# A change to a kernel

A Trainium2 kernel in raw Bass for eight cores. Each change is traced through the code before it is run; then its result is given, and at the end why.

## The inputs

From the reference program:

~~~python
kernel_name = 'mk_seq_postln_d2_jaxref_r8_3ec474'
~~~

The reference program's inputs, by name, type and shape, before any split over the cores:

~~~text
L0_attn_x: float32 [2, 1024, 128]
L0_attn_Wq: float32 [128, 128]
L0_attn_Wk: float32 [128, 128]
L0_attn_Wv: float32 [128, 128]
L0_attn_Wo: float32 [128, 128]
L0_attn_bo: float32 [128]
L0_ffn_q_w: float32 [128, 128]
L0_ffn_q_b: float32 [128]
L0_ffn_k_w: float32 [128, 64]
L0_ffn_k_b: float32 [64]
L0_ffn_v_w: float32 [128, 64]
L0_ffn_v_b: float32 [64]
L0_ffn_o_w: float32 [128, 128]
L0_ffn_o_b: float32 [128]
L0_ffn_router_w: float32 [128, 8]
L0_ffn_router_b: float32 [8]
L0_ffn_w1: float32 [8, 128, 256]
L0_ffn_b1: float32 [8, 256]
L0_ffn_w2: float32 [8, 256, 128]
L0_ffn_b2: float32 [8, 128]
L1_attn_Wq: float32 [16, 128, 64]
L1_attn_Wk: float32 [16, 128, 64]
L1_attn_Wv: float32 [16, 128, 64]
L1_attn_proj_w: float32 [128, 1024]
L1_attn_proj_b: float32 [128]
L1_ffn_gate_w: float32 [14, 128]
L1_ffn_w1: float32 [14, 128, 256]
L1_ffn_b1: float32 [14, 256]
L1_ffn_w2: float32 [14, 256, 128]
L1_ffn_b2: float32 [14, 128]
~~~

## The kernel

This version passes the check below. Parts that the changes do not touch are left out, as marked.

~~~python
from contextlib import ExitStack, contextmanager
import concourse.bass as bass
from concourse import mybir
F32 = mybir.dt.float32
F32R = mybir.dt.float32r
BF16 = mybir.dt.bfloat16
ALU = mybir.AluOpType
ACT = mybir.ActivationFunctionType
AX = mybir.AxisListType
P = 128
D = 128
B, S = 2, 1024
CORES = 8
SHARE = CORES // B
OWN = S // SHARE
OC = OWN // P
H = 16
BANK = 512
CB = BANK // P
CH = S // P
NB = S // BANK
G = 4
HG = H // G
HD = D // H
MROW = 0
ONE = HD
E0, E1 = 8, 14
F = 256
FC = F // P
HS = 64
XP = S // H
NP = OWN // XP
EPS = 1e-5
BIG = 1e30
class Phase:
    def __init__(self, nc, tag):
        self.nc, self.tag, self.buffers, self.semaphores = nc, tag, ExitStack(), []
    def sb(self, name, shape, dt=F32):
        return self.buffers.enter_context(self.nc.sbuf_tensor(f"{self.tag}_{name}", shape, dt))
    def sem(self, name):
        self.semaphores.append(self.nc.alloc_semaphore(name=f"{self.tag}_{name}"))
        return self.semaphores[-1]
    @contextmanager
    def block(self):
        with self.buffers:
            with self.nc.Block() as block:
                yield block
            self.nc.clear_and_free_semaphores(self.semaphores)
            self.nc.all_engine_barrier()
class Banks:
    def __init__(self, ph, tensors):
        self.full = [ph.sem(f"bank{i}_full") for i in range(len(tensors))]
        self.free = [ph.sem(f"bank{i}_free") for i in range(len(tensors))]
        self.tensors = tensors
    def place(self, n):
        return n % len(self.tensors), n // len(self.tensors)
    def claim(self, pe, place):
        b, i = place
        if i:
            pe.wait_ge(self.free[b], i)
        return self.tensors[b]
    def filled(self, eng, place):
        b, i = place
        eng.wait_ge(self.full[b], i + 1)
        return self.tensors[b]
    def read(self, eng, place):
        b, i = place
        eng.wait_ge(self.free[b], i + 1)
class Kept:
    def __init__(self, nc, stack):
        def sb(name, shape, dt=F32):
            return stack.enter_context(nc.sbuf_tensor(name, shape, dt))
# ... lines 73 to 84 left out
        self.s_out = nc.alloc_semaphore(name="output_stored")
        self.s_ex1 = nc.alloc_semaphore(name="second_experts_loaded")
        self.psum = stack.enter_context(nc.psum_tensor("psum", [P, 8, BANK], F32))
    def bank(self, i):
        return self.psum[:, i, :]
    def keep_warm(self, pe, times, cols=BANK, bank=7):
        for _ in range(times):
            pe.matmul(self.bank(bank)[:, 0:cols], self.maskq[:, 0:P], self.maskq[:, 0:cols], start=True, stop=True)
    def fill(self, pe, times, w):
        for _ in range(times):
            pe.matmul(w[:, 0:BANK], self.maskq[:, 0:P], self.maskq[:], start=True, stop=True)
    def load_table(self, act, function, i=0):
        act.activation(self.table[:, i:i + 1], self.ident[:, 0:1], function)
class HeadBuffers:
    def __init__(self, nc, stack, later):
        def sb(name, shape, dt=F32):
            return stack.enter_context(nc.sbuf_tensor(name, shape, dt))
# ... lines 102 to 105 left out
        self.hb = [sb(f"hb{i}", [P, 2]) for i in range(2)]
# ... lines 107 to 110 left out
        self.sums = sb("sums_sb", [P, HG])
        self.pack = sb("pack_sb", [P, 32])
# ... lines 113 to 123 left out
class Load:
    def __init__(self, K, hb, t):
        self.K, self.hb, self.t = K, hb, t
    def place(self, ph):
        self.mf = ph.sb("mask", [P, P])
        self.s_id, self.s_w, self.s_m, self.s_pick, self.s_zero, self.s_clear, self.s_small = (ph.sem(x) for x in (
            "identity", "weights", "masks", "rounded_constants", "zeros", "mask_cleared", "constants"))
        self.s_x = [ph.sem(f"x{n}") for n in range(NB)]
        self.s_t, self.s_xt = ph.sem("transposed"), ph.sem("transposes_out")
    def sync(self, sp):
        K, hb, t = self.K, self.hb, self.t
# ... lines 135 to 142 left out
        for dst, src in small:
            sp.dma_start(dst, src).then_inc(self.s_small, 16)
        sp.wait_ge(self.s_small, 16 * len(small))
    def gpsimd(self, pool):
        pool.memset(self.hb.v[:], 0.0).then_inc(self.s_zero, 1)
# ... lines 148 to 152 left out
        K, hb = self.K, self.hb
# ... lines 154 to 157 left out
        pool.tensor_copy(K.maskq[:, BANK - P:], self.mf[:])
        pool.wait_ge(self.s_pick, 16 * len(rounded))
    def vector(self, dve):
        K, hb = self.K, self.hb
        dve.memset(K.maskq[:], 0.0).then_inc(self.s_clear, 1)
        dve.memset(hb.mz[:].bitcast(F32), 0.0)
        dve.memset(hb.rr[:].bitcast(F32), 0.0)
        for n in range(NB):
            dve.wait_ge(self.s_t, n + 1)
            dve.tensor_copy(hb.XT[:, BANK * n:BANK * n + BANK], K.bank(6 + n)).then_inc(self.s_xt, 1)
    def tensor(self, pe):
        K, hb = self.K, self.hb
        pe.wait_ge(self.s_clear, 1)
        K.keep_warm(pe, 7, BANK - P)
        pe.wait_ge(self.s_id, 16)
        for n in range(NB):
            pe.wait_ge(self.s_x[n], 16)
            for c in range(CB):
                last = pe.transpose(K.bank(6 + n)[:, P * c:P * c + P], hb.X[:, CB * n + c, :], K.ident[:])
            last.then_inc(self.s_t, 1)
        pe.wait_ge(self.s_w, 48)
def project_phase(nc, K, hb, tag, layer, queries, load=None):
    ph = Phase(nc, tag)
    banks = Banks(ph, [K.bank(i) for i in range(6)])
    s_hi = ph.sem("hi_made")
    nq = queries.shape[1]
    width = min(BANK, nq)
# ... lines 185 to 189 left out
    weights, bias, vb = hb.hw[layer], hb.hb[layer], hb.vb[layer]
    rounded = [sum(kind < 2 for kind, _, _ in units[:n + 1]) for n in range(len(units))]
    with ph.block() as block:
        if load:
# ... lines 194 to 196 left out
        def _(pe):
            if load:
                load.tensor(pe)
            for n, (kind, a, cols) in enumerate(units):
                w = banks.claim(pe, banks.place(n))
                if load:
                    pe.wait_ge(load.s_xt, a // BANK + 1)
                if kind < 2:
                    last = pe.matmul(w[:, 0:cols], weights[:, kind, :], (queries if kind else hb.XT)[:, a:a + cols],
                                     start=True, stop=True)
                else:
# ... lines 208 to 212 left out
        def _(act):
            if load:
                act.wait_ge(load.s_clear, 1)
                act.activation(K.table[:, 0:1], K.maskq[:, 0:1], ACT.Identity)
                act.wait_ge(load.s_w, 48)
            for n, (kind, a, cols) in enumerate(units):
                if kind < 2:
                    w = banks.filled(act, banks.place(n))
                    act.activation(hb.hi[kind][:, a:a + cols], w[:, 0:cols], ACT.Identity,
                                   bias=bias[:, kind:kind + 1]).then_inc(s_hi, 1)
        @block.vector
        def _(dve):
            if load:
                load.vector(dve)
                dve.wait_ge(load.s_w, 48)
                dve.wait_ge(load.s_zero, 1)
            for n, (kind, a, cols) in enumerate(units):
                w = banks.filled(dve, banks.place(n))
                if kind < 2:
# ... lines 232 to 234 left out
                else:
                    c = a // P
                    last = dve.tensor_tensor(
                        hb.v[:, c:c + CB].rearrange("p c g (j r) -> p c (g j) r", r=32)[:, :, :, 0:HD],
                        w.rearrange("p (c h r) -> p c h r", c=CB, r=HD),
                        vb[:].rearrange("p (h r) -> p h r", r=HD).unsqueeze(1).broadcast_to([P, CB, H, HD]), ALU.add)
                last.then_inc(banks.free[n % 6], 1)
class Job:
    def __init__(self, g, q0, qw, causal):
        self.g, self.q0, self.qw, self.causal = g, q0, qw, causal
        self.chunks = range((q0 + qw) // P if causal else CH)
        self.halves = range(2 if self.chunks[-1] >= CB else 1)
        self.tiles = [(c, j, n) for c in self.chunks for n in (BANK // self.width(c),)
                      for j in range(0, HG, n)]
        self.maxima = [(c, x, j, n) for x in self.halves for c in range(qw // P)
                       for n in (BANK // self.keys(c, x),) for j in range(0, HG, n)]
    def first(self, c):
        return max(0, P * c - self.q0) if self.causal else 0
    def width(self, c):
        return self.qw - self.first(c)
    def at(self, c, i):
        w = self.width(c)
        return slice(i * w, i * w + w)
    def ends_diagonal(self, i):
        c, j, heads = self.tiles[i]
        return self.causal and P * c >= self.q0 and j + heads == HG
    def keys(self, c, x):
        return min(BANK, self.q0 + P * c + P - BANK * x) if self.causal else BANK
    def diagonal(self, c, x):
        return self.causal and BANK * x + self.keys(c, x) == self.q0 + P * c + P
def attention_steps(jobs, late):
    timed, made, last = [], set(), len(jobs) - 1
    lagging = []
    for n in range(last + 1):
        job, done = jobs[n], 0
        total = sum((HG + HG) * job.width(c) for c in job.chunks)
        for c in job.chunks:
            for i, (chunk, _, heads) in enumerate(job.tiles):
                if chunk == c:
                    timed.append((n + done / total, ("score", n, i)))
                    done += heads * job.width(c)
            lagging.append(("weigh", n, c))
            if len(lagging) > LAG:
                timed.append((n + done / total, lagging.pop(0)))
                done += HG * job.width(c)
                if n and c == LAG - 1:
                    timed.append((n + done / total, ("out", n - 1, 0)))
    timed += [(last + 1.1, weigh) for weigh in lagging] + [(last + 1.5, ("out", last, 0))]
    for n, job in enumerate(jobs):
        count = len(job.maxima)
        timed += [(n - 1 + MAX_FROM + (MAX_TO - MAX_FROM) * (i + 0.5) / count, ("max", n, i)) for i in range(count)]
        timed.append((n - 1 + TOP_AT, ("top", n, 0)))
        for x in job.halves:
            if (job.g, x) not in made:
                made.add((job.g, x))
                timed.append((n - 2 + KEYS_AT + 0.1 * x, ("keys", job.g, x)))
        timed.append((n - 2 + KEYS_AT + 0.25, ("queries", n, 0)))
        if n <= last - late:
            timed += [(n + 2 + RECIPROCAL_AT, ("reciprocal", n, 0)), (n + INVERSE_AT, ("inverse", n, 0))]
        else:
            timed += [(n + at, (kind, n, 0)) for kind, at in (("sums", 1.6), ("spread", 1.7), ("pack", 1.8))]
    return [s for _, s in sorted(timed, key=lambda x: x[0])]
MAX_FROM, MAX_TO, TOP_AT, KEYS_AT, RECIPROCAL_AT, INVERSE_AT = -0.3, 0.7, 0.8, 0.0, 0.1, 2.6
LAG = 2
WORK_STEPS = ("max", "top", "keys", "queries", "inverse", "sums", "spread", "pack")
WORK, TILES = 4, 3
RING, OUTPUTS = 3, 4
def attention_phase(nc, K, hb, tag, jobs, scale, late, ahead=(), clear=False):
    ph = Phase(nc, tag)
    kpad, qp, v, rr = hb.kpad, hb.qp, hb.v, hb.rr
    widest = max(job.qw for job in jobs)
    kc = [ph.sb(f"kc{i}", [P, BANK], F32R) for i in range(2)]
    pr = [ph.sb(f"pr{i}", [P, HG, widest]) for i in range(RING)]
    mx = ph.sb("mx", [P, 2, CB, 2, HG])
    oe = [ph.sb(f"oe{i}", [P, widest]) for i in range(OUTPUTS)]
    inv = [ph.sb(f"inv{i}", [P, widest]) for i in range(2)]
    ct = [ph.sb(f"ct{i}", [P, widest]) for i in range(2)]
    dn = ph.sb("dn", [P, 2, 16])
    rd = ph.sb("rd", [P, 16])
    inverses = [ph.sb(f"inverses{i}", [P, CB * HG]) for i in range(2)]
    rh = ph.sb("rh", [P, 2, 16], F32R)
    banks = Banks(ph, [K.bank(i) for i in range(WORK)])
    tiles = [K.bank(WORK + i) for i in range(TILES)]
    o_ps = K.bank(WORK + TILES)
    s_step = ph.sem("vector_step")
    s_mx = ph.sem("half_maxima")
    s_st, s_p, s_pv, s_oe = (ph.sem(x) for x in ("scores", "exp_done", "weighed", "outputs_read"))
    s_dn, s_rd, s_rr, s_ct = (ph.sem(x) for x in (
        "denominators_spread", "reciprocals", "reciprocals_back", "context"))
    s_ctc = [ph.sem(f"context_packed{i}") for i in range(2)]
    s_ahead = ph.sem("ahead")
    steps, last = attention_steps(jobs, late), len(jobs) - 1
    work = {s: banks.place(n) for n, s in enumerate(s for s in steps if s[0] in WORK_STEPS)}
    tile_no = {s[1:]: n for n, s in enumerate(s for s in steps if s[0] == "score")}
    chunk_no = {s[1:]: n for n, s in enumerate(s for s in steps if s[0] == "weigh")}
    keys_no = {s[1:]: n for n, s in enumerate(s for s in steps if s[0] == "keys")}
    s_kd = [ph.sem(f"keys_padded{i}") for i in range(len(keys_no))]
    DIRECT = len(jobs[0].halves)
    selected = {(s[1], jobs[s[1]].tiles[s[2]][0]): at for at, s in enumerate(
        s for s in steps if s[0] == "score" and jobs[s[1]].ends_diagonal(s[2]))}
    s_sel, s_clear = ph.sem("masked"), ph.sem("planes_cleared")
    chunk_tiles = {}
    for (n, i), at in tile_no.items():
        chunk_tiles[n, jobs[n].tiles[i][0]] = at + 1
    with ph.block() as block:
        @block.sync
        def _(sp):
            for kind, n, i in steps:
                if kind == "keys" and keys_no[n, i] >= DIRECT:
                    at, a = keys_no[n, i], slice(BANK * i, BANK * i + BANK)
                    banks.read(sp, work[kind, n, i])
                    if clear:
                        sp.wait_ge(s_clear, at - DIRECT + 1)
                    for j in range(HG):
                        r = slice(32 * j, 32 * j + 32)
                        sp.dma_start(kpad[r, n, j, a].bitcast(F32), kc[at % 2][r, :].bitcast(F32)).then_inc(s_kd[at], 16)
                if kind == "out" and n <= last - late:
                    qw = jobs[n].qw
                    sp.wait_ge(s_oe, n + 1)
                    sp.dma_start(dn[:, n % 2, 0:qw // 32],
                                 oe[n % OUTPUTS][ONE::32, 0:qw].rearrange("j (a f) -> j a f", a=32)).then_inc(s_dn, 16)
                if kind == "reciprocal":
                    qw = jobs[n].qw
                    sp.wait_ge(s_rd, n + 1)
                    if n:
                        banks.read(sp, work["inverse", n - 1, 0])
                    for part in range(2):
                        sp.dma_start(rr[ONE + part::32, 0:qw].bitcast(F32).rearrange("j (a f) -> j a f", a=32),
                                     rh[:, part, 0:qw // 32].bitcast(F32)).then_inc(s_rr, 16)
                if kind == "out" and n == 0:
                    for dst, src in ahead:
                        sp.dma_start(dst, src).then_inc(s_ahead, 16)
                if kind == "inverse":
                    job = jobs[n]
                    sp.wait_ge(s_ct, n + 1)
                    for j in range(HG):
                        sp.dma_start(hb.ctc[HD * (HG * job.g + j):HD * (HG * job.g + j + 1), job.q0:job.q0 + job.qw],
                                     ct[n % 2][32 * j:32 * j + HD, 0:job.qw]).then_inc(s_ctc[n % 2], 16)
            for i in range(2):
                sp.wait_ge(s_ctc[i], 16 * HG * len(jobs[i:last - late + 1:2]))
            if ahead:
                sp.wait_ge(s_ahead, 16 * len(ahead))
        @block.gpsimd
        def _(pool):
            zero = pool.to_reg(0.0)
            if clear:
                for g, x in [k for k in keys_no if keys_no[k] >= DIRECT]:
                    pool.memset(kpad[:, g, :, BANK * x:BANK * x + BANK].bitcast(F32), 0.0).then_inc(s_clear, 1)
            for s in steps:
                kind, n, i = s
                if kind == "score" and jobs[n].ends_diagonal(i):
                    c = jobs[n].tiles[i][0]
                    x = pr[chunk_no[n, c] % RING][:, :, jobs[n].first(c):jobs[n].first(c) + P]
                    pool.wait_ge(s_p, chunk_tiles[n, c])
                    pool.affine_select(x, x, [[0, HG], [1, P]], ALU.is_ge, zero, base=0,
                                       channel_multiplier=-1).then_inc(s_sel, 1)
                if kind == "inverse":
                    job = jobs[n]
                    banks.read(pool, work[s])
                    if n >= 2:
                        pool.wait_ge(s_ctc[n % 2], 16 * HG * (n // 2))
                    pool.tensor_tensor(ct[n % 2][:, 0:job.qw], oe[n % OUTPUTS][:, 0:job.qw], inv[n % 2][:, 0:job.qw],
                                       ALU.mult).then_inc(s_ct, 1)
        @block.scalar
        def _(act):
            K.load_table(act, ACT.Exp)
            for s in steps:
                kind, n, i = s
                if kind == "keys":
                    at = keys_no[n, i]
                    if at == 0:
# ... lines 406 to 411 left out
                    elif at >= DIRECT:
# ... lines 413 to 415 left out
                        act.activation(kc[at % 2][:], w, ACT.Identity,
                                       bias=hb.onerow[:, HG:]).then_inc(banks.free[work[s][0]], 1)
                if kind in ("queries", "top"):
                    job, w = jobs[n], banks.filled(act, work[s])
                    act.activation(qp[:, job.g, job.q0:job.q0 + job.qw], w[:, 0:job.qw], ACT.Copy)\
                       .then_inc(banks.free[work[s][0]], 1)
                if kind == "score":
                    job = jobs[n]
                    c, j, heads = job.tiles[i]
                    at, a, w = tile_no[n, i], job.first(c), job.width(c)
                    act.wait_ge(s_st, at + 1)
                    if chunk_no[n, c] >= RING:
# ... lines 428 to 431 left out
                if kind == "out":
                    act.wait_ge(s_pv, chunk_no[n, jobs[n].chunks[-1]] + 1)
                    if n >= OUTPUTS:
                        act.wait_ge(s_ct, n - OUTPUTS + 1)
                    act.activation(oe[n % OUTPUTS][:, 0:jobs[n].qw], o_ps[:, 0:jobs[n].qw], ACT.Copy).then_inc(s_oe, 1)
                if kind == "pack":
                    job, w = jobs[n], banks.filled(act, work[s])
                    r = slice(32 * job.g, 32 * job.g + 32)
                    act.activation(hb.ctc[r, job.q0:job.q0 + job.qw], w[r, 0:job.qw], ACT.Copy)\
                       .then_inc(banks.free[work[s][0]], 1)
                if kind == "inverse":
                    w = banks.filled(act, work[s])
                    if n >= 2:
                        act.wait_ge(s_ct, n - 1)
                    act.activation(inv[n % 2][:, 0:jobs[n].qw], w[:, 0:jobs[n].qw], ACT.Copy)\
                       .then_inc(banks.free[work[s][0]], 1)
        @block.vector
        def _(dve):
            for s in steps:
                kind, n, i = s
                if kind == "keys" and 0 < keys_no[n, i] < DIRECT:
                    w, at = banks.filled(dve, work[s]), keys_no[n, i]
                    for j in range(HG):
# ... lines 455 to 457 left out
                    dve.sem_inc(banks.free[work[s][0]], 1)
                if kind == "sums":
                    w, cols = banks.filled(dve, work[s]), HG * (jobs[n].qw // P)
                    dve.reciprocal(inverses[n % 2][:, 0:cols], w[:, 0:cols]).then_inc(banks.free[work[s][0]], 1)
                if kind == "spread":
                    w, qw = banks.filled(dve, work[s]), jobs[n].qw
                    if n - 2 > last - late:
                        banks.filled(dve, work["pack", n - 2, 0])
                    elif n >= 2:
                        dve.wait_ge(s_ctc[n % 2], 16 * HG * (n // 2))
                    dve.tensor_tensor(ct[n % 2][:, 0:qw], oe[n % OUTPUTS][:, 0:qw], w[:, 0:qw], ALU.mult)\
                       .then_inc(banks.free[work[s][0]], 1)
                if kind == "max":
                    job = jobs[n]
                    c, x, j, heads = job.maxima[i]
                    w, keys = banks.filled(dve, work[s]), job.keys(c, x)
                    mz = hb.mz[:, n % 2]
                    if n >= 2 and i == 0:
                        banks.filled(dve, work["top", n - 2, 0])
                    dst = mx[:, n % 2, c, x, j:j + heads] if len(job.halves) == 2 else \
                        mz[:, c, 32 * j + MROW:32 * (j + heads):32]
                    if job.diagonal(c, x):
                        for h in range(heads):
                            last_read = dve.tensor_tensor_reduce(
                                w[:, keys * h:keys * h + keys], w[:, keys * h:keys * h + keys], K.maskq[:, BANK - keys:], -1.0, BIG,
                                ALU.add, ALU.min, dst[:, h:h + 1])
                    else:
                        last_read = dve.reduce_max(dst, w[:, 0:heads * keys].rearrange("p (j k) -> p j k", j=heads),
                                                   AX.X, negate=True)
                    last_read.then_inc(banks.free[work[s][0]], 1)
                    if len(job.halves) == 2 and i == len(job.maxima) - 1:
                        for unit in range(max(0, i - WORK + 1), i + 1):
                            banks.read(dve, work["max", n, unit])
                        dve.tensor_tensor(mz[:, 0:job.qw // P, MROW::32], mx[:, n % 2, 0:job.qw // P, 0, :],
                                          mx[:, n % 2, 0:job.qw // P, 1, :], ALU.min).then_inc(s_mx, 1)
                if kind == "reciprocal":
                    f = jobs[n].qw // 32
                    dve.wait_ge(s_dn, 16 * (n + 1))
                    dve.reciprocal(rd[:, 0:f], dn[:, n % 2, 0:f]).then_inc(s_step, 1)
                    if n:
                        dve.wait_ge(s_rr, 32 * n)
                    dve.wait_ge(s_step, 2 * n + 1)
                    dve.tensor_copy(rh[:, 0, 0:f], rd[:, 0:f]).then_inc(s_step, 1)
                    dve.wait_ge(s_step, 2 * n + 2)
                    dve.tensor_tensor(rh[:, 1, 0:f], rd[:, 0:f], rh[:, 0, 0:f].bitcast(F32), ALU.subtract)\
                       .then_inc(s_rd, 1)
        @block.tensor
        def _(pe):
            pairs = 0
            for s in steps:
                kind, n, i = s
                if kind == "keys":
                    w = banks.claim(pe, work[s])
                    pe.matmul(w, hb.pick[:, 0, n], hb.hi[0][:, BANK * i:BANK * i + BANK], start=True, stop=False)
                    pe.matmul(w, hb.pick[:, 1, n], hb.lo[0][:, BANK * i:BANK * i + BANK], start=False,
                              stop=True).then_inc(banks.full[work[s][0]], 1)
                if kind in ("queries", "top"):
                    job, w = jobs[n], banks.claim(pe, work[s])
                    a = slice(job.q0, job.q0 + job.qw)
                    if kind == "top" and len(job.halves) == 2:
                        pairs += 1
                        pe.wait_ge(s_mx, pairs)
                    elif kind == "top":
                        for unit in range(max(0, len(job.maxima) - WORK), len(job.maxima)):
                            banks.read(pe, work["max", n, unit])
                    pe.matmul(w[:, 0:job.qw], hb.pick[:, 2, job.g], hb.hi[1][:, a], start=True, stop=False)
                    last_pass = pe.matmul(w[:, 0:job.qw], hb.pick[:, 3, job.g], hb.lo[1][:, a], start=False,
                                          stop=kind == "queries")
                    if kind == "top":
                        for c in range(job.qw // P):
                            last_pass = pe.matmul(w[:, P * c:P * c + P], hb.mz[:, n % 2, c, :], K.identr[:], start=False,
                                                  stop=c == job.qw // P - 1)
                    last_pass.then_inc(banks.full[work[s][0]], 1)
                if kind == "max":
                    job = jobs[n]
                    c, x, j, heads = job.maxima[i]
                    w, keys = banks.claim(pe, work[s]), job.keys(c, x)
                    if n + i == 0:
                        K.keep_warm(pe, 14 if clear else 5)
                    if i == 0:
                        banks.read(pe, work["queries", n, 0])
                        for y in job.halves:
                            pe.wait_ge(s_kd[keys_no[job.g, y]], HG if keys_no[job.g, y] < DIRECT else 16 * HG)
                    for h in range(heads):
                        q = job.q0 + P * c
                        last = pe.matmul(w[:, keys * h:keys * h + keys], qp[:, job.g, q:q + P],
                                         kpad[:, job.g, j + h, BANK * x:BANK * x + keys], start=True, stop=True)
                    last.then_inc(banks.full[work[s][0]], 1)
                if kind == "score":
                    job = jobs[n]
                    c, j, heads = job.tiles[i]
                    at, a, w = tile_no[n, i], job.first(c), job.width(c)
                    if i == 0:
                        banks.read(pe, work["top", n, 0])
                    if at >= TILES:
                        pe.wait_ge(s_p, at - TILES + 1)
                    for h in range(heads):
                        last = pe.matmul(tiles[at % TILES][:, job.at(c, h)], kpad[:, job.g, j + h, P * c:P * c + P],
                                         qp[:, job.g, job.q0 + a:job.q0 + job.qw], start=True, stop=True)
                    last.then_inc(s_st, 1)
                if kind == "weigh":
                    job, c = jobs[n], i
                    a = job.first(c)
# ... lines 561 to 593 left out
                if kind == "inverse":
                    w = banks.claim(pe, work[s])
                    pe.wait_ge(s_rr, 32 * (n + 1))
                    pe.matmul(w[:, 0:jobs[n].qw], hb.sel[:], rr[:, 0:jobs[n].qw], start=True,
                              stop=True).then_inc(banks.full[work[s][0]], 1)
WARM = 14
def norm_phase(nc, K, tag, X, XT, add, hb=None, out=None, split=False, router=None):
    ph = Phase(nc, tag)
    chunks = X.shape[1]
# ... lines 603 to 619 left out
    with ph.block() as block:
        @block.sync
        def _(sp):
            if out is not None:
                ov = out.rearrange("(c p) d -> p c d", p=P)
                for n in range(nb):
                    sp.wait_ge(s_x, n + 1)
                    sp.dma_start(ov[:, cb * n:cb * n + cb, :], X[:, cb * n:cb * n + cb, :]).then_inc(K.s_out, 16)
                sp.wait_ge(K.s_out, 16 * nb)
        @block.gpsimd
        def _(pool):
            for n in range(nb):
                xs = X[:, cb * n:cb * n + cb, :]
                other = xs if add == "moe" else K.acc[:] if add == "clip" else bias.unsqueeze(1).broadcast_to([P, cb, D])
                pool.tensor_tensor(z[:, n], xs, other, ALU.add).then_inc(s_z, 1)
        @block.scalar
        def _(act):
            def evacuate(n):
                w = banks.filled(act, banks.place(n))
                a = slice(cols * n, cols * n + cols)
                last = act.activation(XT[:, a], w[:, 0:cols], ACT.Copy)
                if split:
                    last.then_inc(s_xt, 1)
                    last = act.activation(K.xh[:, a], w[:, 0:cols], ACT.Copy)
                    last.then_inc(s_xh, 1)
                    act.wait_ge(s_xh, n + 1)
                    act.sem_inc(banks.free[n % 2], 1)
                else:
                    last.then_inc(banks.free[n % 2], 1)
# ... lines 649 to 660 left out
            if add == "context":
                w = banks.filled(act, banks.place(nb))
                act.activation(K.xto[:], w[:, 0:OWN], ACT.Copy).then_inc(banks.free[nb % 2], 1)
        @block.vector
        def _(dve):
            steps = [0]
            def then(ins):
                steps[0] += 1
                ins.then_inc(s_v, 1)
                dve.wait_ge(s_v, steps[0])
# ... lines 671 to 743 left out
def route_phase(nc, K, hb, tag, rw):
    ph = Phase(nc, tag)
    mt = ph.sb("mt", [D, OWN])
    s_y, s_mt, s_xh = ph.sem("projected"), ph.sem("mt"), ph.sem("rounded")
    w = K.bank(0)[:, 0:OWN]
    with ph.block() as block:
        @block.tensor
        def _(pe):
            pe.matmul(w, hb.hw[1][:, 3, :], hb.ctc[:, 0:OWN], start=True, stop=True).then_inc(s_y, 1)
            K.keep_warm(pe, 8)
            pe.wait_ge(s_mt, 1)
            for c in range(OC):
                pe.matmul(K.bank(6)[:, P * c:P * c + rw.shape[1]], mt[:, P * c:P * c + P], rw[:], start=True, stop=True)
        @block.scalar
        def _(act):
            act.wait_ge(s_y, 1)
            act.activation(mt[:], w, ACT.Identity, bias=hb.ob[:]).then_inc(s_mt, 1)
            act.activation(K.xh[:], w, ACT.Identity, bias=hb.ob[:]).then_inc(s_xh, 1)
        @block.vector
        def _(dve):
            dve.wait_ge(s_mt, 1)
            dve.wait_ge(s_xh, 1)
            dve.tensor_tensor(K.xl[:], mt[:], K.xh[:].bitcast(F32), ALU.subtract)
class Experts:
    def __init__(self, nc, stack, tag, experts):
        def sb(name, shape, dt=F32):
            return stack.enter_context(nc.sbuf_tensor(f"{tag}_{name}", shape, dt))
        self.n = experts
        self.w1 = sb("w1", [D, experts, F])
        self.w2 = sb("w2", [P, experts, FC, D])
        self.b1 = sb("b1", [P, experts, FC])
        self.b2 = sb("b2", [P, D])
    def split_buffers(self, nc, stack):
        self.w1h, self.w1l = (stack.enter_context(nc.sbuf_tensor(f"w1{x}_{self.n}", [D, self.n, F], F32R)) for x in "hl")
    def loads(self, t, n):
        loads = [(self.b1[:], t[f"b1_{n}"]), (self.b2[:], t[f"b2_{n}"])]
        for e in range(self.n):
            loads += [(self.w1[:, e, :], t[f"w1_{n}"][e]),
                      (self.w2[:, e], t[f"w2_{n}"][e].rearrange("(c p) d -> p c d", p=P))]
        return loads
def experts_phase(nc, K, ex, tag, weights, floor, plus, ahead=(), later=(), split=False):
    ph = Phase(nc, tag)
    E = ex.n
# ... lines 787 to 799 left out
    s_comb, s_ct, s_ctr, s_b, s_acc = (ph.sem(x) for x in ("combine", "combine_t", "combine_t_read", "bias", "added"))
    s_g, s_dn, s_wh = ph.sem("gelu"), ph.sem("down"), ph.sem("w1_rounded")
    s_ahead = ph.sem("ahead")
    DOWN = len(down_ps)
    def over(x):
        return x.unsqueeze(2).broadcast_to([P, OC, E])
    with ph.block() as block:
        @block.sync
        def _(sp):
            for dst, src in ahead:
                sp.dma_start(dst, src).then_inc(s_ahead, 16)
            for dst, src in later:
                sp.dma_start(dst, src).then_inc(K.s_ex1, 16)
            if ahead:
                sp.wait_ge(s_ahead, 16 * len(ahead))
        @block.gpsimd
        def _(pool):
            pool.memset(comb[:], 0.0).then_inc(s_comb, 1)
            for e in range(0 if split else E):
                pool.wait_ge(s_wh, e + 1)
                pool.tensor_tensor(ex.w1l[:, e, :], ex.w1[:, e, :], ex.w1h[:, e, :].bitcast(F32),
                                   ALU.subtract).then_inc(s_ws, 1)
        @block.scalar
        def _(act):
# ... lines 824 to 829 left out
            for e in range(E):
                w = up_banks.filled(act, up_banks.place(e))
                if e >= 2:
                    act.wait_ge(s_dn, e - 1)
                for f in range(FC):
                    last = act.activation(hid[e % 2][:, f, :], w[:, OWN * f:OWN * f + OWN], ACT.Gelu,
# ... lines 836 to 839 left out
                if e == 1:
                    act.wait_ge(s_ct, 1)
                    act.activation(combt[:], K.bank(7)[:, 0:OWN].rearrange("p (c t) -> p c t", c=OC),
                                   ACT.Copy).then_inc(s_ctr, 1)
        @block.vector
        def _(dve):
            steps = [0]
            def then(ins):
                steps[0] += 1
                ins.then_inc(s_v, 1)
                dve.wait_ge(s_v, steps[0])
# ... lines 851 to 877 left out
            for e in range(E):
                dve.wait_ge(s_dn, e + 1)
                for c in range(OC):
                    dve.wait_ge(s_acc, OC * e + c + 1)
# ... lines 882 to 884 left out
        def _(pe):
            def up(e):
                if not split:
                    pe.wait_ge(s_ws, e + 1)
                w = up_banks.claim(pe, up_banks.place(e))
                for f in range(FC):
                    a, r = slice(P * f, P * f + P), slice(OWN * f, OWN * f + OWN)
                    pe.matmul(w[:, r], ex.w1h[:, e, a], K.xh[:], start=True, stop=False)
                    pe.matmul(w[:, r], ex.w1h[:, e, a], K.xl[:], start=False, stop=False)
                    last = pe.matmul(w[:, r], ex.w1l[:, e, a], K.xh[:], start=False, stop=True)
                last.then_inc(up_banks.full[e % 3], 1)
            def down(e):
                up_banks.read(pe, up_banks.place(e))
                pe.wait_ge(s_g, (FC - 1) * (e + 1))
                if e >= DOWN:
                    pe.wait_ge(s_acc, OC * (e - DOWN + 2))
                for c in range(OC):
                    for f in range(FC):
                        last = pe.matmul(down_ps[e % DOWN][:, P * c:P * c + P], hid[e % 2][:, f, P * c:P * c + P],
                                         ex.w2[:, e, f, :], start=(f == 0), stop=(f == FC - 1))
                last.then_inc(s_dn, 1)
            up(0)
            up(1)
            for e in range(E):
                if e < E - 2:
                    up(e + 2)
                if e == min(2, E - 1):
                    pe.wait_ge(s_comb, 2)
                    for c in range(OC):
                        last = pe.transpose(K.bank(7)[:, P * c:P * c + P], comb[:, c, :], K.ident[:])
                    last.then_inc(s_ct, 1)
                    pe.wait_ge(s_ctr, 1)
                    for c in range(OC):
# ... lines 918 to 920 left out
class RowWeights:
    def __init__(self, nc, stack):
        def sb(name, shape):
            return stack.enter_context(nc.sbuf_tensor(name, shape, F32))
        self.wq = sb("wq", [D, H * HS])
        self.wk = sb("wk", [D, H * HS])
        self.wv = sb("wv", [D, H * HS])
        self.pw = sb("pw", [P, H // 2, D])
ROW_TILES = [(c, x) for c in range(CH) for x in (1, 0) if x or c < CB]
ROW_MAXIMA = [(c, x) for c in range(CH - 1, -1, -1) for x in (0, 1) if c >= CB or not x]
ROW_PROJECTIONS = [(kind, h) for kind in "qkv" for h in range(2)]
ROW_WORK, ROW_SCORES = 4, 2
ROW_WORK_STEPS = ("project", "max", "top", "denominators", "out")
def row_tile(c, x):
    return max(BANK * x, P * c), BANK * x + BANK
def row_steps():
    timed, lagging = [], []
    for n in range(NP):
        done, total = 0, sum(4 * (S - P * c) for c in range(CH))
# ... lines 940 to 958 left out
ROW_LAG = 2
ROW_MAX_FROM, ROW_MAX_TO, ROW_TOP_AT = 0.05, 0.95, (0.99, 0.85)
ROW_DENOMINATORS_AT = (1.05, 1.4), (0.93, 1.4)
def rows_phase(nc, K, rw, tag, scale, spare, ex, loaded):
    ph = Phase(nc, tag)
# ... lines 964 to 973 left out
    on = [ph.sb(f"on{n}", [P, BANK]) for n in range(NP)]
    vd = [nc.dram_tensor(f"{tag}_values{i}", [P * H, HS], F32).ap() for i in range(OC)]
# ... lines 976 to 985 left out
    TILES, UNITS = len(ROW_TILES), len(ROW_MAXIMA)
    chunk_tiles = {c: i + 1 for i, (c, _) in enumerate(ROW_TILES)}
    def heads(x, rows, h, odd):
        return x[rows, :].rearrange("p (t i) -> p i t", i=H)[:, 8 * h + odd:8 * h + 8:2, :]
    with ph.block() as block:
# ... lines 991 to 1061 left out
        def _(dve):
            dve.wait_ge(s_const, 2)
            for s in steps:
# ... lines 1065 to 1075 left out
                if kind == "max":
# ... lines 1077 to 1088 left out
                    if (c, x) == (CB, 1):
                        banks.read(dve, work[s])
                        dve.tensor_tensor(mz[:, n % 2, CB:, HS], mx[:, n % 2, :, 0], mx[:, n % 2, :, 1],
                                          ALU.min).then_inc(s_mx, 1)
                if kind == "weigh" and i:
                    if i == 1:
# ... lines 1095 to 1099 left out
                if kind == "denominators":
# ... lines 1101 to 1103 left out
                    a = slice(BANK // 2 * i, BANK // 2 * i + BANK // 2)
                    dve.reciprocal(ri[:, a], w[:, 0:BANK // 2]).then_inc(banks.free[work[s][0]], 1)
                    if i:
                        for x in range(2):
# ... lines 1108 to 1114 left out
        def _(pe):
            for s in steps:
# ... lines 1117 to 1143 left out
                if kind == "top":
# ... lines 1145 to 1149 left out
                    else:
                        for unit in range(UNITS - ROW_WORK, UNITS):
                            banks.read(pe, work["max", n, unit])
                    for c in range(CB):
                        last = pe.matmul(w[:, P * c:P * c + P], mz[:, n % 2, CB * i + c, :], K.identr[:],
                                         start=True, stop=True)
                    last.then_inc(banks.full[work[s][0]], 1)
                if kind == "score":
                    c, x = ROW_TILES[i]
                    a, b = row_tile(c, x)
                    at, pair, s0 = TILES * n + i, n // 2, S * (n % 2)
                    if i < 2:
                        pe.wait_ge(s_kb, 16 * (pair + 1))
                        pe.wait_ge(s_one, pair + 1)
                        banks.read(pe, work["top", n, x])
                    if at >= ROW_SCORES:
                        pe.wait_ge(s_p, at - ROW_SCORES + 1)
                    w = tiles[at % ROW_SCORES]
                    pe.matmul(w[:, 0:b - a], ka[pair][:, s0 + P * c:s0 + P * c + P], qa[pair][:, s0 + a:s0 + b],
                              start=True, stop=False)
                    pe.matmul(w[:, 0:b - a], kb[pair][0:HS + 1, s0 + P * c:s0 + P * c + P],
                              qb[pair][0:HS + 1, s0 + a:s0 + b], start=False, stop=True).then_inc(s_st, 1)
                if kind == "weigh":
                    pe.wait_ge(s_sel, CH * n + i + 1)
                    if i == 0:
# ... lines 1175 to 1192 left out
                    last.then_inc(banks.full[work[s][0]], 1)
                if kind == "out":
                    w = banks.claim(pe, work[s])
                    if n == OC - 1:
                        K.keep_warm(pe, 12, bank=ROW_WORK)
                    pe.wait_ge(s_on, 2 * n + 2)
                    for e in range(H // 2):
                        for m in range(2):
                            last = pe.matmul(w[HS * m:HS * m + HS, 0:D], on[2 * n + m][:, e::H // 2], rw.pw[:, e, :],
                                             start=(e == 0), stop=(e == H // 2 - 1))
                    last.then_inc(banks.full[work[s][0]], 1)
def build(nc, t):
    with ExitStack() as stack:
        K = Kept(nc, stack)
        ex0 = Experts(nc, stack, "ex0", E0)
        layer0 = ExitStack()
        hb = HeadBuffers(nc, layer0, ex0)
        project_phase(nc, K, hb, "project0", 0, hb.XT, Load(K, hb, t))
        small = [(hb.hw[1][:], t["hw1"]), (hb.hb[1][:], t["hb1"]), (hb.vb[1][:], t["vb1"].partition_broadcast(P)),
                 (hb.bo[:], t["bo0"].partition_broadcast(P)), (hb.ob[:], t["ob1"]), (hb.own[:], t["own"]),
                 (K.pb[:], t["pb2"].partition_broadcast(P))]
        for i, (w, b, rank) in enumerate(K.router):
            small += [(w[:], t[f"rw{i}"]), (b[:], t[f"rb{i}"].partition_broadcast(P)), (rank[:], t[f"rank{i}"])]
        attention_phase(nc, K, hb, "attn0", [Job(g, q0, qw, True) for q0, qw, g in CAUSAL_ORDER], HD ** -0.5, 3, small,
                        clear=True)
        norm_phase(nc, K, "norm0", hb.X, hb.XT, "context", hb=hb)
        project_phase(nc, K, hb, "project1", 1, K.xto[:])
        attention_phase(nc, K, hb, "attn1", [Job(g, 0, OWN, False) for g in range(G)], (HD // 2) ** -0.5, 2,
                        ex0.loads(t, 0))
        route_phase(nc, K, hb, "route0", K.router[0][0])
        layer0.close()
        with ExitStack() as layer1:
            ex1 = Experts(nc, layer1, "ex1", E1)
            rw = RowWeights(nc, layer1)
            second = ex1.loads(t, 1)
            ex1.split_buffers(nc, layer1)
            with ExitStack() as moe0:
                ex0.split_buffers(nc, moe0)
                experts_phase(nc, K, ex0, "moe0", K.router[0], 0.0, 1e-8, later=second,
                              ahead=[(rw.wq[:], t["wq2"]), (rw.wk[:], t["wk2"]),
                                     (rw.wv[:], t["wv2"]), (rw.pw[:], t["pw2"])])
            norm_phase(nc, K, "norm1", K.xo, K.xto, "moe")
            rows_phase(nc, K, rw, "attn2", HS ** -0.5, ex0.w1, ex1, 16 * len(second))
            norm_phase(nc, K, "norm2", K.xo, K.xto, "rows", split=True, router=K.router[1][0])
            experts_phase(nc, K, ex1, "moe1", K.router[1], 1e-10, 0.0, split=True)
        norm_phase(nc, K, "norm3", K.xo, K.xto, "clip", out=t["out"])
CAUSAL_ORDER = [(0, BANK, 0)] + [(BANK, BANK, g) for g in range(G)] + [(0, BANK, g) for g in range(1, G)]
def kernel(**inputs):
    import numpy as np
    import concourse.bacc as bacc
    from concourse.bass_utils import run_bass_kernel_spmd
    a = {n: np.asarray(v) for n, v in inputs.items()}
    f32 = np.float32
    def head_columns(w, stride, hd):
        out = np.zeros(w.shape[:-1] + (H, HD), f32)
        out[..., :hd] = w.reshape(w.shape[:-1] + (H, stride))[..., :hd]
        return out.reshape(w.shape[:-1] + (H * HD,))
    def head_weights(wk, bk, wq, bq, wv, bv, wo, hd):
        return (np.stack([head_columns(wk, hd, hd), head_columns(wq, HD, hd), head_columns(wv, hd, hd),
                          head_columns(wo.T, hd, hd).T], axis=1),
                np.stack([head_columns(bk, hd, hd), head_columns(bq, HD, hd)], axis=1), head_columns(bv, hd, hd))
    zero = np.zeros(D, f32)
    rows = np.arange(P)
    later = rows[:, None] < rows[None, :]
    pick = np.zeros((P, 4, G, P), f32)
    for g in range(G):
        for j in range(HG):
            for r in range(HD):
                src, dst = HD * (HG * g + j) + r, 32 * j + r
                pick[src, 0, g, [dst + HD, dst + 3 * HD]] = 1.0
                pick[src, 1, g, dst + 2 * HD] = 1.0
                pick[src, 2, g, [dst + HD, dst + 2 * HD]] = 1.0
                pick[src, 3, g, dst + 3 * HD] = 1.0
    hw0, hb0, vb0 = head_weights(a["L0_attn_Wk"], zero, a["L0_attn_Wq"], zero, a["L0_attn_Wv"], zero, a["L0_attn_Wo"], HD)
    lat = D // 2
    hw1, hb1, vb1 = head_weights(a["L0_ffn_k_w"], a["L0_ffn_k_b"], a["L0_ffn_q_w"], a["L0_ffn_q_b"], a["L0_ffn_v_w"],
                                 a["L0_ffn_v_b"], a["L0_ffn_o_w"][:lat], HD // 2)
    wq, wk, wv = (a[f"L1_attn_W{x}"].transpose(1, 0, 2) for x in "qkv")
    arrays = {
# ... lines 1272 to 1275 left out
        "pick": pick,
        "sel": ((rows[:, None] // 32 == rows[None, :] // 32) & (rows[:, None] % 32 // 2 == ONE // 2)).astype(f32),
        "sums": ((rows[:, None] // 32 == np.arange(HG)) & (rows[:, None] % 32 == ONE)).astype(f32),
        "pack": ((rows[:, None] // 32 == np.arange(32) // HD) & (rows[:, None] % 32 == np.arange(32) % HD)).astype(f32),
        "hw0": hw0, "hb0": hb0, "vb0": vb0, "bo0": a["L0_attn_bo"],
        "hw1": hw1, "hb1": hb1, "vb1": vb1, "ob1": a["L0_ffn_o_b"].reshape(D, 1),
        "rw0": a["L0_ffn_router_w"],
        "rb0": a["L0_ffn_router_b"],
        "rank0": np.tile(np.arange(E0, 0, -1, dtype=f32), (P, 1)),
# ... lines 1285 to 1291 left out
        "rank1": np.tile(np.arange(E1, 0, -1, dtype=f32), (P, 1)),
    }
    for n, layer in enumerate(("L0_ffn", "L1_ffn")):
        experts = a[f"{layer}_b2"].shape[0]
        arrays[f"w1_{n}"] = a[f"{layer}_w1"]
# ... lines 1297 to 1299 left out
    each = [{"x": a["L0_attn_x"][i // SHARE], "own": np.tile(np.eye(SHARE, dtype=f32)[i % SHARE], (P, 1))}
            for i in range(CORES)]
    nc = bacc.Bacc("TRN2", target_bir_lowering=False, num_devices=1)
    feeds, tensors = [{} for _ in range(CORES)], {}
    for name in list(arrays) + ["x", "own"]:
# ... lines 1305 to 1307 left out
        tensors[name] = nc.dram_tensor(f"in_{name}", per_core[0].shape, mybir.dt.from_np(per_core[0].dtype),
                                       kind="ExternalInput").ap()
    tensors["out"] = nc.dram_tensor("out", (OWN, D), F32, kind="ExternalOutput").ap()
    build(nc, tensors)
    result = run_bass_kernel_spmd(nc, feeds, core_ids=list(range(CORES)))
    return np.concatenate([result.results[i]["out"] for i in range(CORES)]).reshape(B, S, D)
~~~

## The check

Each version is built for the chip and then run in the instruction-level simulator with its race detector on. The run must end, and the outputs must be finite and agree with the reference within bounds. A version can fail by a data race, a semaphore race, a deadlock, NaN or inf, wrong values, a read of memory that it has not written, or a refusal by the build. The simulator fills memory that was never written with NaN and refuses most reads of bytes that still belong to an earlier tile.

## Change 1, to the kernel above

~~~diff
--- before.py
+++ after.py
@@ -263,38 +263,49 @@
     def diagonal(self, c, x):
         return self.causal and BANK * x + self.keys(c, x) == self.q0 + P * c + P
 def attention_steps(jobs, late):
-    timed, made, last = [], set(), len(jobs) - 1
-    lagging = []
-    for n in range(last + 1):
-        job, done = jobs[n], 0
-        total = sum((HG + HG) * job.width(c) for c in job.chunks)
+    last, starts = len(jobs) - 1, [0]
+    for job in jobs:
+        starts.append(starts[-1] + sum(job.width(c) for c in job.chunks) / BANK)
+    starts.append(starts[-1] + 1)
+    def at(n, share):
+        n = min(n, last + 1)
+        return starts[0] + (n + share) * (starts[1] - starts[0]) if n < 0 else \
+            starts[n] + share * (starts[n + 1] - starts[n])
+    timed, made, lagging, outs = [], set(), [], {}
+    for n, job in enumerate(jobs):
+        done, total = 0, sum((HG + HG) * job.width(c) for c in job.chunks)
         for c in job.chunks:
             for i, (chunk, _, heads) in enumerate(job.tiles):
                 if chunk == c:
-                    timed.append((n + done / total, ("score", n, i)))
+                    timed.append((at(n, done / total), ("score", n, i)))
                     done += heads * job.width(c)
             lagging.append(("weigh", n, c))
             if len(lagging) > LAG:
-                timed.append((n + done / total, lagging.pop(0)))
+                timed.append((at(n, done / total), lagging.pop(0)))
                 done += HG * job.width(c)
                 if n and c == LAG - 1:
-                    timed.append((n + done / total, ("out", n - 1, 0)))
-    timed += [(last + 1.1, weigh) for weigh in lagging] + [(last + 1.5, ("out", last, 0))]
+                    outs[n - 1] = at(n, done / total)
+    timed += [(at(last + 1, 0.1), weigh) for weigh in lagging]
+    outs[last] = at(last + 1, 0.5)
+    timed += [(outs[n], ("out", n, 0)) for n in outs]
     for n, job in enumerate(jobs):
         count = len(job.maxima)
-        timed += [(n - 1 + MAX_FROM + (MAX_TO - MAX_FROM) * (i + 0.5) / count, ("max", n, i)) for i in range(count)]
-        timed.append((n - 1 + TOP_AT, ("top", n, 0)))
+        for i in range(count):
+            share = MAX_FROM + (MAX_TO - MAX_FROM) * (i + 0.5) / count
+            timed.append((at(n - 2, 1 + share) if share < 0 else at(n - 1, share), ("max", n, i)))
+        timed.append((at(n - 1, TOP_AT), ("top", n, 0)))
         for x in job.halves:
             if (job.g, x) not in made:
                 made.add((job.g, x))
-                timed.append((n - 2 + KEYS_AT + 0.1 * x, ("keys", job.g, x)))
-        timed.append((n - 2 + KEYS_AT + 0.25, ("queries", n, 0)))
+                timed.append((at(n - 2, KEYS_AT + 0.1 * x), ("keys", job.g, x)))
+        timed.append((at(n - 2, KEYS_AT + 0.25), ("queries", n, 0)))
         if n <= last - late:
-            timed += [(n + 2 + RECIPROCAL_AT, ("reciprocal", n, 0)), (n + INVERSE_AT, ("inverse", n, 0))]
+            timed += [(outs[n] + RECIPROCAL_AFTER, ("reciprocal", n, 0)), (outs[n] + INVERSE_AFTER, ("inverse", n, 0))]
         else:
-            timed += [(n + at, (kind, n, 0)) for kind, at in (("sums", 1.6), ("spread", 1.7), ("pack", 1.8))]
+            timed += [(outs[n] + 0.2 * i + 0.2, (kind, n, 0)) for i, kind in enumerate(("sums", "spread", "pack"))]
     return [s for _, s in sorted(timed, key=lambda x: x[0])]
-MAX_FROM, MAX_TO, TOP_AT, KEYS_AT, RECIPROCAL_AT, INVERSE_AT = -0.3, 0.7, 0.8, 0.0, 0.1, 2.6
+MAX_FROM, MAX_TO, TOP_AT, KEYS_AT = -0.3, 0.7, 0.8, 0.0
+RECIPROCAL_AFTER, INVERSE_AFTER = 2.5, 4.5
 LAG = 2
 WORK_STEPS = ("max", "top", "keys", "queries", "inverse", "sums", "spread", "pack")
 WORK, TILES = 4, 3
@@ -1217,7 +1228,7 @@
                         clear=True)
         norm_phase(nc, K, "norm0", hb.X, hb.XT, "context", hb=hb)
         project_phase(nc, K, hb, "project1", 1, K.xto[:])
-        attention_phase(nc, K, hb, "attn1", [Job(g, 0, OWN, False) for g in range(G)], (HD // 2) ** -0.5, 2,
+        attention_phase(nc, K, hb, "attn1", [Job(g, q0, qw, False) for q0, qw, g in OWN_ORDER], (HD // 2) ** -0.5, 3,
                         ex0.loads(t, 0))
         route_phase(nc, K, hb, "route0", K.router[0][0])
         layer0.close()
@@ -1236,7 +1247,9 @@
             norm_phase(nc, K, "norm2", K.xo, K.xto, "rows", split=True, router=K.router[1][0])
             experts_phase(nc, K, ex1, "moe1", K.router[1], 1e-10, 0.0, split=True)
         norm_phase(nc, K, "norm3", K.xo, K.xto, "clip", out=t["out"])
-CAUSAL_ORDER = [(0, BANK, 0)] + [(BANK, BANK, g) for g in range(G)] + [(0, BANK, g) for g in range(1, G)]
+CAUSAL_ORDER = [(0, BANK // 2, 0), (BANK // 2, BANK // 2, 0)] + [(BANK, BANK, g) for g in range(G)] + [(0, BANK, g) for g in range(1, G - 1)] + \
+               [(BANK // 2, BANK // 2, G - 1), (0, BANK // 2, G - 1)]
+OWN_ORDER = [(0, P, 0), (P, P, 0)] + [(0, OWN, g) for g in range(1, G - 1)] + [(0, P, G - 1), (P, P, G - 1)]
 def kernel(**inputs):
     import numpy as np
     import concourse.bacc as bacc
~~~

### Trace

**Step 1. The diff, hunk by hunk.**
- `attention_steps`: times are now measured in units of BANK score columns (`starts`, `at`). `out` steps are collected in `outs` and appended after all score and weigh steps. `reciprocal`, `inverse`, `sums`, `spread` and `pack` are timed from `outs[n]`. No buffer is resized, but the common step order of every engine changes, and with it the numbering of banks 0 to 3 (`work`) and of the step-counted semaphores.
- Constants: `RECIPROCAL_AFTER, INVERSE_AFTER = 2.5, 4.5` replace the old pair.
- attn1: six jobs from `OWN_ORDER`, `late` 2 becomes 3.
- `CAUSAL_ORDER`: ten jobs instead of eight. Groups 0 and 3 have their low half cut in two.

**Step 2. Do the smaller jobs keep legal shapes?**
Job(0, 0, 256): widths 256, 128, so 2 and 4 heads per tile. Job(q0=256, qw=256): chunks 0 to 3, widths 256, 256, 256, 128. Its maxima have 384 keys (1 head) and 512 keys (1 head). Each tile spans at most 512 columns, one bank.
attn1 with qw=128 gives four heads per tile and 8 maxima over two halves.
Job 0 of attn0 has 3 maxima, fewer than WORK=4. `range(max(0, len(job.maxima) - WORK), ...)` starts at 0 there. `DIRECT` remains 1 for attn0 and 2 for attn1. Shapes hold.

**Step 3. Job starts in attn0.**
Column sums over 512 are 0.75, 1.75, then 6.5 four times, then 2.5, 2.5, 1.75, 0.75. Hence `starts` = 0, 0.75, 2.5, 9, 15.5, 22, 28.5, 31, 33.5, 35.25, 36, and the appended 37. `last` = 9 and `last - late` = 6, so jobs 0 to 6 use reciprocal/inverse and jobs 7 to 9 use sums/spread/pack.

**Step 4. The `out` times.**
An `out` for n-1 is set at chunk 1 of job n, when the last weigh of n-1 has been popped.
- Job 1: done 4096 of 7168, `outs[0]` = 1.75.
- Job 2: 8192 of 26624, `outs[1]` = 4.5. Likewise 11, 17.5, 24 for n = 2, 3, 4.
- Job 6: 7168 of 10240 = 0.7, `outs[5]` = 30.25. Job 7: `outs[6]` = 32.75.
- Job 8: `outs[7]` = 34.5. Job 9 has two chunks, so done = total and `outs[8]` = 36.0. `outs[9]` = 36.5.

Does weigh (n, 0) ever precede out n-1? It is popped at chunk 2, after more `done`, or at 36.1 for job 9. No: `out` always comes first, although a score with equal time may now go ahead of it. That score uses `tiles`, not `o_ps`.

**Step 5. Late and early steps.**
`reciprocal` for 0 to 6: 4.25, 7, 13.5, 20, 26.5, 32.75, 35.25.
`inverse` for 0 to 6: 6.25, 9, 15.5, 22, 28.5, 34.75, 37.25.
Sums/spread/pack: job 7 at 34.7, 34.9, 35.1; job 8 at 36.2, 36.4, 36.6; job 9 at 36.7, 36.9, 37.1.

sync's `banks.read(sp, work["inverse", n - 1, 0])` needs inverse n-1 ahead of reciprocal n. The closest case is inverse 5 at 34.75 against reciprocal 6 at 35.25, which is in order.

**Step 6. Does ACT's ring of four outputs block?**
`act.wait_ge(s_ct, n - OUTPUTS + 1)`: out 9 (36.5) needs s_ct >= 6, which is inverse 5 (34.75). Out 8 needs inverse 4 (28.5), and out 7 needs inverse 3 (22). These point backwards, so this ring is not a blocker.

**Step 7. Can s_dn be met by two DMAs?**
`outs[5]` + 2.5 = 32.75 equals `outs[6]`. The sort is stable and outs are appended first, so sync issues the out 6 copy before reciprocal 5. Both copies increment `s_dn` by 16, and DVE's wait for reciprocal 5 is `16 * (n + 1)` = 96. sync has no wait between the two copies that covers copy 5's completion. The Trainium skill's page on DMA says two DMAs in flight on one semaphore can fill each other's count. attn1 has the same tie: `outs[0]` = 2.5, so reciprocal 0 falls at 5.0 with `outs[1]` = 5.0. This is a possible semaphore race; in a usual schedule copy 5 is long finished by then.

**Step 8. Does `spread` wait for something behind it?**
The DVE lines are:
`if n - 2 > last - late: banks.filled(dve, work["pack", n - 2, 0])`
`elif n >= 2: dve.wait_ge(s_ctc[n % 2], 16 * HG * (n // 2))`.
- Job 7: 5 > 6 is false. The wait is s_ctc[1] >= 64·3 = 192, the batches of jobs 1, 3, 5. Inverse 5 at 34.75 precedes spread 7 at 34.9. Satisfied in order.
- Job 8: 6 > 6 is false. The wait is s_ctc[0] >= 64·4 = 256. Its only increments are sync's `inverse` DMAs for jobs 0, 2, 4, 6, each 4·16 = 64. Jobs 0, 2, 4 reach 192, so the batch of job 6 is required.
- Inverse 6 stands at 37.25, behind spread 8 at 36.4.

**Step 9. Can the other engines reach inverse 6 while DVE stands at spread 8?**
sync's inverse 6 needs `s_ct` >= 7 from Pool. Pool needs `banks.read(pool, work[s])`, which is ACT's copy of that bank, and ACT needs `banks.filled`, which is PE's matmul for inverse 6.

PE walks the same steps. After spread 8 the work steps are pack 8, sums 9, spread 9, pack 9, inverse 6. No max, top, keys or queries step falls in between: top 9 is at `at(8, 0.8)` = 34.9. With four banks, pack 9 takes the same bank as spread 8. `pe.wait_ge(self.free[b], i)` therefore waits for the `banks.free` increment that DVE's spread 8 multiply carries.

PE's own sums/spread/pack code is in the left-out lines 561 to 593, so an earlier wait there is not assumed. ACT shows the same order: its pack 8 and pack 9 `banks.filled` waits precede its inverse 6.

If those omitted lines claim banks as every printed work step does, PE stops at pack 9 at the latest. Independently, ACT's pack 9 precedes its inverse 6 and needs job 9's product, which DVE writes only after spread 8. The cycle is DVE spread 8 → sync → Pool → ACT → PE → DVE spread 8.

**Step 10. Would the old order have done this?**
Formerly `last - late` was 4, spread 6 was at 7.7 and inverse 4 at 6.6, so the same wait pointed backwards. The new 4.5-unit delay, beside short final jobs, reverses it. attn1 does not: inverse 2 is at 9 + 4.5 = 13.5 and spread 4 at 14.9.

**Step 11. Weighing.**
There are two faults. The `s_dn` tie is met earlier in the step order, but it needs an unfavourable DMA completion, or a detector that treats the two copies as unordered. The `s_ctc[0]` >= 256 wait of spread 8 in attn0 cannot be met on any schedule, because its last 64 counts come from a step behind it. The forecast is that the run stops in the first attention phase with engines waiting on each other; a semaphore race on `s_dn` is the second possibility.

Verdict before the run: it deadlocks (chance of passing: 3 in 100).

### Result

The version failed with a semaphore race.

~~~text
SemaphoreRace: SP (I-302) increments semaphore 116:attn0_denominators_spread from 96 to 112 and is not ordered after DVE (I-1378)'s wait for it >= 96, which can be met by SP (I-300) (incremented it to 96) and also by this update: on hardware the wait may pass after either.
~~~

## Trying a fix

Step 7: `I-300` is likely the out 5 copy (to 96), `I-302` out 6's (to 112), and `I-1378` DVE's wait in reciprocal 5. One cure is to have reciprocal precede the next out that is spread this way, here and in attn1. Step 8's late inverse 6 is on the same constants line, so both are shortened.

~~~diff
--- before.py
+++ after.py
@@ -306,5 +306,5 @@
     return [s for _, s in sorted(timed, key=lambda x: x[0])]
 MAX_FROM, MAX_TO, TOP_AT, KEYS_AT = -0.3, 0.7, 0.8, 0.0
-RECIPROCAL_AFTER, INVERSE_AFTER = 2.5, 4.5
+RECIPROCAL_AFTER, INVERSE_AFTER = 2.0, 3.0
 LAG = 2
 WORK_STEPS = ("max", "top", "keys", "queries", "inverse", "sums", "spread", "pack")
~~~

Consecutive outs that are spread this way stand at least 2.5 apart, so with 2.0 sync waits for `s_rd` of job n before copy n+1. Inverse 6 moves to 35.75, ahead of spread 8 at 36.4; inverse n stays ahead of reciprocal n+1. In attn1 inverse 2 is at 12.0, spread 4 at 14.9. Bank numbers shift, and the left-out lines could hide an order not seen here, but every printed wait points backwards. Chance of passing: 86 in 100.

The patched version passed the check.

The pass confirms the new order in the simulator; the patched version was not run on a chip. It cures the race: SP's `s_rd` wait now precedes each next spread copy. It gives up part of the change's delay, 0.5 and 1.5 units. The two shifts were not tested apart, so a need for the inverse shift is recounted, not proven. The cure rests on each gap between such outs being longer than the 2.0 delay, and the smallest is 2.5; `s_dn` stays one counter for both parities of `dn`.

## Why change 1 failed

A wait on a shared DMA counter is sound only if the next increment is ordered after that wait or after the increments it counted. The message reports an increment that is not ordered after the wait and could itself meet it. Before the change, reciprocal n stood at n + 2.1 and out n+1 at n + 2.25 or later, so SP's `sp.wait_ge(s_rd, n + 1)` came between the two copies.

A chip can be harmed: the Trainium skill's page on DMA says that a later DMA's engine increments can fill an earlier one's count, so DVE could read stale `dn`. That outcome was not run.

The trace in hindsight. Step 7 found the exact pair, the tie and the value 96. It then discounted them with "in a usual schedule copy 5 is long finished by then", and step 11 ranked the fault second as needing "an unfavourable DMA completion, or a detector that treats the two copies as unordered". The detector judges order, not timing. Place in the step list also counted: reciprocal 5 at 32.75 precedes spread 8 at 36.4, so the race is met before the blocked wait.

The deadlock of steps 8 and 9 recounts correctly, with its stated reservation about left-out lines, but no run showed it: the race stopped the failing version first, and the patched version moves inverse 6 to 35.75, before spread 8.

The attn1 tie at 5.0 is also right and was not shown by a run; the patched version puts reciprocal 0 at 4.5, before out 1.

To carry over. When a schedule change moves steps that share one DMA-counted semaphore, check that each increment the consumer's wait does not count is ordered after that wait or after the increments that the wait counts; if it is ordered after neither, forecast the semaphore race even when timing looks generous, and compare where each fault falls in the step list before ranking them.
